# A change to a kernel

A Trainium2 kernel in raw Bass. Each change is traced through the code before it is run; then its result is given, and at the end why.

## The inputs

From the reference program:

~~~python
kernel_name = 'mk_adaln_ffn_d1_seqx_r4_5d9a81'
~~~

The reference program's inputs, by name, type and shape:

~~~text
x: float32 [32, 256, 256]
fside_BxSxS_0: float32 [32, 256, 256]
itok_B_18_1004: int32 [32]
L0_cond_Wq: float32 [256, 256]
L0_cond_bq: float32 [256]
L0_cond_Wk: float32 [256, 256]
L0_cond_bk: float32 [256]
L0_cond_Wv: float32 [256, 256]
L0_cond_bv: float32 [256]
L0_cond_Wo: float32 [256, 256]
L0_cond_bo: float32 [256]
L0_cond_b_prev: float32 [1, 1, 256]
L0_cond_b_self: float32 [1, 1, 256]
L0_ffn_wqkv: float32 [2, 256, 1536]
L0_ffn_q_scale: float32 [2, 64]
L0_ffn_k_scale: float32 [2, 64]
L0_ffn_wo: float32 [2, 512, 256]
L0_ffn_ln_g: float32 [2, 256]
L0_ffn_ln_b: float32 [2, 256]
L0_ffn_w1: float32 [2, 256, 1364]
L0_ffn_b1: float32 [2, 1364]
L0_ffn_w2: float32 [2, 682, 256]
L0_ffn_b2: float32 [2, 256]
~~~

## The kernel

This version passes the check below. Parts that the changes do not touch are left out, as marked.

~~~python
from contextlib import ExitStack
import numpy as np
import concourse.bass as bass
from concourse import mybir
F32 = mybir.dt.float32
BF16 = mybir.dt.bfloat16
I32 = mybir.dt.int32
ALU = mybir.AluOpType
ACT = mybir.ActivationFunctionType
AX_X = mybir.AxisListType.X
P = 128
N = 256
D = 256
KD = D // P
TILES = N // P
CH = 16
CDH = D // CH
VW = 32
C_SCALE = 1.0 / np.sqrt(CDH)
TERMS = 6
PACK = TERMS * CDH + 1
PARTS = 3
KPACK = PACK + PARTS
CPB = 8
GROUP = P // VW
GROUPS = CH // GROUP
LAG = 8
SOFT = 4
DEPTH = 2
FH = 8
FDH = 64
INNER = FH * FDH
HP = INNER // P
HID = int(D * 4 * 2 / 3)
HFULL = HID // P
HREST = HID - HFULL * P
HK = HFULL + 1
GREST = 64
LASTW = GREST + HREST
W1T = 2 * HFULL + 1
QK_SCALE = 8.0
NEG = -1.0e30
LN_EPS = 1e-5
NORM_FLOOR = 1e-24
C_IDENT = 0
C_MASK = C_IDENT + P
C_POS = C_MASK + 3 * P
C_COS = C_POS + N
C_SIN = C_COS + TILES * 2 * FDH
C_COLS = C_SIN + TILES * 2 * FDH
ACT_TURNS = (1, 3, 5, 7)
def rotate_steps(l):
    def project(t):
        return [("qk", (l, t, c)) for c in range(2)]
    return (project(0) + [("rotate", (l, 0)), ("combine", (l, 0))] + project(1)
            + [("rotate", (l, 1))] + [("turn", (l, 0, s)) for s in range(2)]
            + [("combine", (l, 1))] + [("turn", (l, 1, s)) for s in range(2)])
def attention_steps(l):
    steps = [("value_rows", (l, t)) for t in range(TILES)] + [("scores", (l, 0)), ("scores", (l, 1))]
    for p in range(HP):
        steps += [("normalize", (l, p)), ("turn_probs", (l, 2 * p)), ("turn_probs", (l, 2 * p + 1))]
        steps += [("scores", (l, p + 2))] if p + 2 < HP else []
        steps += [("weigh", (l, p))]
    return steps + [("out_proj", (l, m)) for m in range(KD)]
def attention_banks():
    uses = []
    for name, (l, n) in attention_steps(0):
        uses += [(name, 2 * n), (name, 2 * n + 1)] if name == "scores" else [(name, n)] if name != "normalize" else []
    return uses
def feed_forward_steps(l):
    return ([("mean", (l, 0)), ("variance", (l, 0))] + [("hidden", (l, f)) for f in range(HK)]
            + [("down", (l, m)) for m in range(KD)])
def head_steps():
    steps = []
    for u in range(CH + LAG + 2):
        if u < CH:
            steps.append(("score", u))
            if u % GROUP == GROUP - 1:
                steps.append(("split", u // GROUP))
        if u % GROUP == 1 and GROUP < u < CH + GROUP:
            steps.append(("turn_max", u // GROUP - 1))
        if LAG <= u < CH + LAG:
            steps.append(("prob", u - LAG))
        if u >= LAG + GROUP and (u - LAG) % GROUP == 1:
            steps.append(("value", (u - LAG) // GROUP - 1))
    return steps
CONDITION = ([("rows", 0), ("project", 0), ("part", 1), ("project", 1), ("project", 2), ("turn_q", 0), ("part", 0),
              ("project", 3), ("project", 4), ("own_key", 0)]
             + head_steps() + [("mix", n) for n in range(3)])
ROTATE = [rotate_steps(l) for l in range(DEPTH)]
ATTEND = [attention_steps(l) for l in range(DEPTH)]
FEED = [feed_forward_steps(0), feed_forward_steps(1) + [("finish", 0)]]
CONDITIONING = {name for name, n in CONDITION}
SCRATCH = 8192
ORDER = dict(
    PE=((57, 24, 27, 1),
        "SSARASNSSASASARSARSAANARRNNSAANNAANAASAARASSSRANAAASASSSANSAASSAARSARAANARRASRNAASRASSARNARRNASSAASA"
        "ARSSSAASSRASAANNSNNNSSNSSAASSARSAASSARSRNRARSRANSA"),
    DVE=((56, 22, 27, 1),
        "SRRRRAASASSASSASAANSARNARSRARNANSSNAAAAAASANNAASSSSAAAASAARASSSSAASNRRNARRRRARNAAAASSNASASAASAAAASAS"
        "SSAASASRAANNSANNASNAARNSAARSSSSRSRSRSRSSNRNNAASNSS"),
    Activation=((56, 24, 26, 0),
        "NASASSAAARSASANSAAARNNRAAAASARSSANRAANSNNSAASAASSSRSSASASSASSAARNAARSNARAARNRAASRANARASASSAAARSASAAS"
        "RSSRARSSANANNRNNRNSNSSSSNAAASSSSNAASAARASARSSRRRAS"),
# ... lines 105 to 108 left out
HEAD = dict(
    PE=(
# ... lines 111 to 113 left out
    DVE=(
# ... lines 115 to 117 left out
    Activation=(
        "AAAAAAAAAAAAAAAAAAAAAAAAAAAAAAAAAAAAAAAAAAAAAAAAAAAAAAAAAARAARRRRAAAARRARRRRAAAAAARAASAASSAAAAAAAAAA"
        "AAAAAAAAAAAASASAASSAASAASSAASASAAASSSSSAASSSSASANASRAANRAAAAARSRRSRRNRRAAAAAAASANNANRRANRNANAAAASAAS"
        "ASSNSAAAAASASASAASASRAASASSSSARARASAASSSRRASAAARSAAASARARSRAARARSR"),
# ... lines 122 to 126 left out
TAIL = dict(
    PE=(
        "SSRSSSSRSRSSRSRSNSSSSSSSRSSRNSNRSRRSNRNRNSNSNSNNRSSNSRSSSRRRNSNRSNNNNSNSRSSNSSSSSNSSRSRRNRSRSNSSSSSS"
        "NSSSSSNSNNNNSSNNSSSSSSSNRNRSRRRNNRRSRNRNRRNRSNSNSSSSSSSSSNSSSSSSSSSNSSNNNNNNNNNNN"),
    DVE=(
        "ASSSSSSSRSSSSSSSSSRRRSNSSRSSRSRRNRNRRRSNNNSNSRNRNRNSSSSSSRNRSRRRSNNSNSNSNNRSSSSSRSRSNNRSSNSSNSSSSSSS"
        "RNRSSSSSNNNNSNNSSSSSSSSRRSNNSSNNRNNRRRRRNNRRNSSNRSSRSSSSSSSNSSNSSSSSSNSSSNNNNNNNNNNN"),
    Activation=(
        "ASRNSSSSSSSSRSRRRSSSSSNSSSSSRSNRSRRSRNRNRSNNNNSSNSNRSSNRRRSSSRNNSRNSNNNNNSSSSSSSNSSRSRRSSSNRRRSSSSNS"
        "SSSSSSNNNNNNSSSSNSSSSSNSSNRNRRRRNNRRRSNRRSNRNRNNNSSSSSSSSSSSSSSSNSSSSSSSSNNNNNNNNNNN"),
# ... lines 137 to 141 left out
STREAMS = dict(
    A=[(0,) + step for step in CONDITION],
    R=[(1 + l,) + step for l in range(DEPTH) for step in ROTATE[l]],
    S=[(1 + l,) + step for l in range(DEPTH) for step in ATTEND[l]],
    N=[(1 + l,) + step for l in range(DEPTH) for step in FEED[l]])
def passes_of(engine):
    cuts, letters = ORDER[engine]
    lists = {}
    for letter, cut in zip(STREAMS, cuts):
        steps = STREAMS[letter]
        lists[letter] = [(lag + 1, name, n) for lag, name, n in steps[cut:]] + steps[:cut]
    return lists, letters
def body_of(engine):
    lists, letters = passes_of(engine)
    taken = {letter: iter(steps) for letter, steps in lists.items()}
    body = [next(taken[letter]) for letter in letters]
    assert len(body) == sum(len(steps) for steps in STREAMS.values())
    return body
def edge_of(engine, passes, letters, seqs):
    lists = passes_of(engine)[0]
    taken = {letter: [(i - lag, name, n) for i in passes for lag, name, n in steps if 0 <= i - lag < seqs]
             for letter, steps in lists.items()}
    assert sorted(letters) == sorted(letter for letter, steps in taken.items() for step in steps)
    taken = {letter: iter(steps) for letter, steps in taken.items()}
    return [next(taken[letter]) for letter in letters]
LAST = dict(PE=(0, "mix", 2), DVE=(0, "mix", 1), Activation=(0, "mix", 2), Pool=(0, "split", GROUPS - 1))
LAGS = 3
PER = dict(
    rows_loaded=32, res_loaded=16, out_stored=16,
    in_turned=2, in_copied_dve=1, in_copied_act=1,
    projected=5, biased=4, query_turned=1, self_product=1, self_score=TILES, self_floor=1,
    key_high=KD, query_high=1, key_rest=KD, query_rest=1, key_mid=1, query_mid=1, key_low=1, query_low=1,
    cq_placed=16 * TERMS, ck_placed=16 * (TERMS + 1),
    c_scored=CH, c_max=CH, c_shift=GROUPS, c_split=4 * GROUPS, m_turned=GROUPS, m_copied=GROUPS, m_loaded=16 * GROUPS,
    c_turned=CH, c_probs=CH, c_pv=CH, co_copied=GROUPS, co_turned=1, self_arg=1, self_prob=1, c_mix=5,
    attn_turned=1, attn_copied=1, cond_out=1, x_start=KD,
    out_turned=1, out_ready=1,
)
PER_LAYER = dict(
    qk=TILES * 2, qk_copied=TILES * 2, squared=TILES, v_out=TILES, v_copied=TILES,
    sum_squares=TILES, floored=TILES, inv_norm=TILES, rot_cos=TILES,
    rot_sin=TILES * 2, rotated=TILES, k_scaled=TILES,
    qk_turned=TILES * 2, q_ready=TILES, k_ready=TILES,
    scored=FH, masked=FH * 2, neg_max=HP, probs=FH * 2,
    inv_sum=HP, probs_scaled=FH * 2, p_turned=FH, p_copied_act=len(ACT_TURNS), p_copied_dve=FH - len(ACT_TURNS),
    pv=FH, o_copied=HP, wo_out=KD, x_attn=KD,
    x_added=1, mean=1, centered=1, dev_squared=1, dev_added=1, variance=1, std=1,
    rstd=1, normed=1, w1_out=HK, gelu=HK, geglu=HK,
    w2_out=KD, x_ffn=KD
)
def adaln_ffn_kernel(nc, x, side, lens, wq, bq, wk, bk, wv, bv, cwo, bo, b_prev, b_self,
                     wqkv, q_scale, k_scale, wo, ln_g, ln_b, w1, b1, w2, b2, consts, out,
                     seqs):
    with ExitStack() as ctx:
        def sb(name, shape, dt=F32):
            return ctx.enter_context(nc.sbuf_tensor(name, shape, dt))
        def sem(name):
            return ctx.enter_context(nc.semaphore(name))
        cst = sb("cst", [P, C_COS])
        ident = cst[:, C_IDENT:C_IDENT + P]
        mask = cst[:, C_MASK:C_MASK + 3 * P]
        pos = cst[:, C_POS:C_POS + N]
        ident_h = sb("ident_h", [P, P], BF16)
        ones = sb("ones", [P, P])
        mean_w = sb("mean_w", [P, P])
        cw_s = sb("cw_s", [P, KD, 3 * D])
        cwo_s = sb("cwo_s", [P, KD, D])
        bo_s = sb("bo_s", [P, KD])
        bias_x = sb("bias_x", [P, 2 * D])
        bias_f = sb("bias_f", [P, 3 * D])
        key_mask = sb("key_mask", [seqs, N], BF16)
        key_bias = sb("key_bias", [P, KD])
        wqkv_s = sb("wqkv_s", [P, DEPTH, KD, 3 * INNER])
        wo_s = sb("wo_s", [P, DEPTH, HP, D])
        w1_s = sb("w1_s", [P, DEPTH, KD, 2 * HID])
        w1_last = sb("w1_last", [P, DEPTH, KD, LASTW])
        w2_s = sb("w2_s", [P, DEPTH, HK, D])
        b1_s = sb("b1_s", [P, DEPTH, W1T])
        b2_s = sb("b2_s", [P, DEPTH, KD])
        ln_gs = sb("ln_gs", [P, DEPTH, KD])
# ... lines 222 to 234 left out
        def shifted(x):
            return x[:, :, :].rearrange("p k t -> p (k t)")[:, 1:1 + KD * N].rearrange("p (k t) -> p k t", k=KD)
        def by_dim(ap):
            return ap.rearrange("p (j b d) -> p b d j", j=CH // 2, b=2)
        def in_order(ap):
            return ap.rearrange("p (b d j) -> p b d j", j=CH // 2, b=2)
        class Area:
            def __init__(self, name, cols):
                self.ap, self.at, self.cols = sb(name, [P, cols]), 0, cols
            def take(self, cols):
                self.at += cols
                assert self.at <= self.cols, (self.at, self.cols)
                return self.ap[:, self.at - cols:self.at]
# ... lines 248 to 256 left out
        front.at = 0
# ... lines 258 to 263 left out
        front.at = max(front.at, end_first)
# ... lines 265 to 280 left out
        hn = feed.take(KD * N).rearrange("p (k t) -> p k t", k=KD)
        gate = feed.take(2 * N).rearrange("p (b t) -> p b t", b=2)
        hid = feed.take(HK * N).rearrange("p (k t) -> p k t", k=HK)
        c_self = sb("c_self", [P, TILES, CH])
        c_nself = sb("c_nself", [P, TILES, CH])
# ... lines 286 to 295 left out
        inv = sb("inv", [P, DEPTH, TILES, 2 * FH])
        f_mx = sb("f_mx", [P, DEPTH, TILES, FH])
        f_nb = sb("f_nb", [P, DEPTH, TILES, FH])
        f_sum = sb("f_sum", [P, DEPTH, TILES, FH])
        f_inv = sb("f_inv", [P, DEPTH, TILES, FH])
        area = attn.ap
        brow = area[:, 0:3 * D]
        bcol = area[:, 3 * D:3 * D + 4]
        bwide = area[:, 1024:1024 + 4 * P].rearrange("p (s k c) -> p s k c", s=2, k=KD)
        lens_i = area[0:seqs, 2048:2049].bitcast(I32)
        lens_f = area[0:seqs, 2200:2201]
        raw = area[:, 4096:4096 + KD * 2 * D].rearrange("p (k c) -> p k c", k=KD)
        qk_sc = area[:, 2304:2304 + DEPTH * 2 * FDH].rearrange("p (l s d) -> p l s d", l=DEPTH, s=2)
        b1_raw = area[:, 2600:2600 + DEPTH * W1T].rearrange("p (l c) -> p l c", l=DEPTH)
        turns = area[:, 3072:3072 + C_COLS - C_COS]
        ps = ctx.enter_context(nc.psum_tensor("ps", [P, 8, 512], F32))
        R0, T0, N0, C0 = 0, 1, 4, 6
        S = {name: sem(name) for name in PER}
        SL = [{name: sem(f"{name}_{l}") for name in PER_LAYER} for l in range(DEPTH)]
        cond_loaded = sem("cond_loaded")
        layers_loaded = sem("layers_loaded")
        setup_pool = sem("setup_pool")
        setup_wide = sem("setup_wide")
        setup_b = sem("setup_b")
        setup_layers = sem("setup_layers")
        setup_done = sem("setup_done")
        COND_LOADS = 12
        LAYER_LOADS = 12 * DEPTH + 3
        def upto(seq, name, n):
            return seq * (PER[name] if name in PER else PER_LAYER[name]) + n
        TURNING = [(name, n) for name, n in head_steps() if name in ("score", "turn_max", "prob", "value")]
        def c_bank(name, n):
            return C0 + TURNING.index((name, n)) % 2
        BANKS = attention_banks()
        def t_bank(name, n):
            return T0 + BANKS.index((name, n)) % 3
        def previous(l, seq):
            first = isinstance(seq, int) and seq <= 1 and l == 0
            if first:
                return (0, 0) if seq == 1 else None
            if l == 0:
                return 1, seq - 2
            if isinstance(seq, int) and seq == seqs - 1:
                return 1, seq - 1
            return 0, seq + 1
        def run(eng, engine, step, layers_setup):
            body = body_of(engine)
            steps = edge_of(engine, range(LAGS), HEAD[engine], seqs)
            for i in range(LAGS, seqs):
                steps += [(i - lag, name, n) for lag, name, n in body]
            steps += edge_of(engine, range(seqs, seqs + LAGS), TAIL[engine], seqs)
            for seq, name, n in steps:
                step(seq, name, n)
                if (seq, name, n) == LAST[engine]:
                    layers_setup()
        def copy_probs(eng, copy, seq, l, h):
            if h >= 4:
                eng.wait_ge(SL[l]["pv"], upto(seq, "pv", h - 3))
            eng.wait_ge(SL[l]["p_turned"], upto(seq, "p_turned", h + 1))
            copy(pT[:, h % 4, :], ps[:, t_bank("turn_probs", h), 0:3 * P]).then_inc(
                SL[l]["p_copied_act" if h in ACT_TURNS else "p_copied_dve"], 1)
        block = ctx.enter_context(nc.Block())
        @block.sync
        def _(sp):
            def load(dst, src, loaded, column=False):
                sp.dma_start(dst, src, allow_slow_non_contiguous=column).then_inc(loaded, 16)
            def row(v, width):
                return v.rearrange("(a n) -> a n", a=1).broadcast_to([P, width])
            def load_rows(seq):
                sp.dma_start(x_rows[:, :, :], x[bass.ds(seq, 1)].rearrange(
                    "b (t p) d -> p (b t) d", p=P)).then_inc(S["rows_loaded"], 16)
                sp.dma_start(f_rows[:, :, :], side[bass.ds(seq, 1)].rearrange(
                    "b (t p) d -> p (b t) d", p=P)).then_inc(S["rows_loaded"], 16)
            def load_residual(seq):
                sp.dma_start(res_rows[:, :, :], x[bass.ds(seq, 1)].rearrange(
                    "b (t p) d -> p (b t) d", p=P)).then_inc(S["res_loaded"], 16)
            load(cst[:, :], consts[:, 0:C_COS], cond_loaded)
            for i, w in enumerate((wq, wk, wv)):
                load((raw[:, :, 0:D], raw[:, :, D:2 * D], cw_s[:, :, 2 * D:3 * D])[i],
                     w.rearrange("(k p) n -> p k n", p=P), cond_loaded)
            load(cwo_s[:, :, :], cwo.rearrange("(k p) n -> p k n", p=P), cond_loaded)
            load(bo_s[:, :], bo.rearrange("(k p) -> p k", p=P), cond_loaded, True)
            for i, b in enumerate((bq, bk, bv)):
                load(brow[:, i * D:(i + 1) * D], row(b, D), cond_loaded)
            load(bcol[:, 0:2], b_prev.rearrange("a b (k p) -> p (a b k)", p=P), cond_loaded, True)
            load(bcol[:, 2:4], b_self.rearrange("a b (k p) -> p (a b k)", p=P), cond_loaded, True)
            load(lens_i, lens.rearrange("(p a) -> p a", a=1), cond_loaded, True)
            load_rows(0)
            load_residual(0)
            sp.wait_ge(setup_pool, 14)
            load(turns, consts[:, C_COS:C_COLS], layers_loaded)
            for l in range(DEPTH):
                load(wqkv_s[:, l], wqkv[l].rearrange("(k p) n -> p k n", p=P), layers_loaded)
                load(wo_s[:, l], wo[l].rearrange("(k p) n -> p k n", p=P), layers_loaded)
                load(w1_s[:, l], w1[l].rearrange("(k p) n -> p k n", p=P), layers_loaded)
                load(w2_s[:, l, 0:HFULL], w2[l, 0:HFULL * P].rearrange("(k p) n -> p k n", p=P), layers_loaded)
                load(w2_s[0:HREST, l, HFULL], w2[l, HFULL * P:HID], layers_loaded)
                load(b1_raw[:, l, 0:HFULL], b1[l, HID:HID + HFULL * P].rearrange("(k p) -> p k", p=P), layers_loaded, True)
                load(b1_raw[:, l, HFULL:2 * HFULL], b1[l, 0:HFULL * P].rearrange("(k p) -> p k", p=P), layers_loaded, True)
                load(b1_raw[0:HREST, l, W1T - 1:W1T],
                     b1[l, HFULL * P:HID].rearrange("(p a) -> p a", a=1), layers_loaded, True)
                load(b1_raw[GREST:LASTW, l, W1T - 1:W1T],
                     b1[l, HID + HFULL * P:2 * HID].rearrange("(p a) -> p a", a=1), layers_loaded, True)
                load(b2_s[:, l, :], b2[l].rearrange("(k p) -> p k", p=P), layers_loaded, True)
                load(ln_gs[:, l, :], ln_g[l].rearrange("(k p) -> p k", p=P), layers_loaded, True)
                load(ln_bs[:, l, :], ln_b[l].rearrange("(k p) -> p k", p=P), layers_loaded, True)
            for s, scales in enumerate((q_scale, k_scale)):
                load(qk_sc[:, :, s, :], scales.rearrange("(a l) d -> a l d", a=1).broadcast_to([P, DEPTH, FDH]), layers_loaded)
            def place(to, placed, made, s, part, seq, terms):
                sp.wait_ge(S[made], upto(seq, made, PER[made]))
                for m in terms:
                    sp.dma_start(to[m * CDH:(m + 1) * CDH, :, :], parts[:, s, part, :]).then_inc(S[placed], 16)
            def place_parts(seq):
                if seq > 0:
                    sp.wait_ge(S["c_turned"], upto(seq, "c_turned", 0))
                sp.dma_start(cKT[PACK - 1:PACK, :, :], key_mask[seq:seq + 1, :].rearrange("p (a t) -> p a t", a=1)
                             .broadcast_to([1, CH, N])).then_inc(S["ck_placed"], 16)
                place(cKT, "ck_placed", "key_high", 1, 0, seq, (0, 1, 5))
                place(cKT, "ck_placed", "key_mid", 1, 1, seq, (2, 3))
                place(cQT, "cq_placed", "query_high", 0, 0, seq, (0, 2, 4))
                place(cKT, "ck_placed", "key_low", 1, 2, seq, (4,))
                place(cQT, "cq_placed", "query_mid", 0, 1, seq, (1, 3))
                place(cQT, "cq_placed", "query_low", 0, 2, seq, (5,))
            def load_maxima(seq):
                for g in range(GROUPS):
                    sp.wait_ge(S["m_copied"], upto(seq, "m_copied", g + 1))
                    sp.dma_start(cQT[PACK:KPACK, GROUP * g:GROUP * (g + 1), :],
                                 m_rows[0:PARTS * GROUP, g, :]).then_inc(S["m_loaded"], 16)
            def store(seq):
                sp.wait_ge(S["out_ready"], upto(seq, "out_ready", 1))
                sp.dma_start(out[bass.ds(seq, 1)].rearrange("b (t p) d -> p (b t) d", p=P),
                             res_rows[:, :, :]).then_inc(S["out_stored"], 16)
                sp.wait_ge(S["out_stored"], upto(seq, "out_stored", 16))
            def next_rows(seq):
                sp.wait_ge(S["in_turned"], upto(seq, "in_turned", 2))
                load_rows(seq + 1)
# ... lines 432 to 443 left out
        def _(pool):
# ... lines 445 to 448 left out
            for one in (X_cond, X_attn[0], X_attn[1], X_ffn):
                nc.gpsimd.memset(one[:, :, 0:1], 0.0).then_inc(setup_pool, 1)
            nc.gpsimd.memset(hid[:, HFULL, :], 0.0).then_inc(setup_pool, 1)
            nc.gpsimd.memset(w2_s[:, :, HFULL, :], 0.0).then_inc(setup_pool, 1)
            nc.gpsimd.memset(cV[:, :, :, CDH:VW], 0.0).then_inc(setup_pool, 1)
            pool.wait_ge(setup_pool, 11)
# ... lines 455 to 460 left out
            def layers_setup():
                pool.wait_ge(setup_done, 2)
            def cond(seq, name, n):
                if name == "own_key":
                    pool.wait_ge(S["biased"], upto(seq, "biased", 2))
                    nc.gpsimd.tensor_tensor(prod[:, :, :], qk_c[:, :, 0:D], qk_c[:, :, D:2 * D],
                                            ALU.mult).then_inc(S["self_product"], 1)
                if name == "split":
                    g = n
                    unit = ones[:, 0:TILES * GROUP].rearrange("p (t j) -> p t j", t=TILES)
                    shift, rest_m = c_nb[:, :, GROUP * g:GROUP * (g + 1)], m_rest[:, :, GROUP * g:GROUP * (g + 1)]
                    pool.wait_ge(S["c_shift"], upto(seq, "c_shift", g + 1))
                    nc.gpsimd.tensor_tensor(m_parts[:, :, g, 0, :], shift, unit, ALU.mult).then_inc(S["c_split"], 1)
                    pool.wait_ge(S["c_split"], upto(seq, "c_split", 4 * g + 1))
                    nc.gpsimd.tensor_tensor(rest_m, shift, m_parts[:, :, g, 0, :],
                                            ALU.subtract).then_inc(S["c_split"], 1)
                    pool.wait_ge(S["c_split"], upto(seq, "c_split", 4 * g + 2))
                    nc.gpsimd.tensor_tensor(m_parts[:, :, g, 1, :], rest_m, unit, ALU.mult).then_inc(S["c_split"], 1)
                    pool.wait_ge(S["c_split"], upto(seq, "c_split", 4 * g + 3))
                    nc.gpsimd.tensor_tensor(m_parts[:, :, g, 2, :], rest_m, m_parts[:, :, g, 1, :],
# ... lines 481 to 486 left out
            def layer(seq, name, n):
# ... lines 488 to 494 left out
                elif name == "mean":
# ... lines 496 to 498 left out
                    if was:
                        pool.wait_ge(SL[was[0]]["normed"], upto(was[1], "normed", 1))
                    nc.gpsimd.tensor_tensor(xsum, both[:, 0, :], both[:, 1, :], ALU.add).then_inc(SL[l]["x_added"], 1)
                elif name == "variance":
                    pool.wait_ge(SL[l]["dev_squared"], upto(seq, "dev_squared", 1))
                    nc.gpsimd.tensor_tensor(hsum, hsq[:, 0, :], hsq[:, 1, :], ALU.add).then_inc(SL[l]["dev_added"], 1)
            def step(seq, name, n):
                (cond if name in CONDITIONING else layer)(seq, name, n)
            run(pool, "Pool", step, layers_setup)
        @block.scalar
        def _(act):
            act.wait_ge(setup_done, 1)
            def layers_setup():
                act.wait_ge(setup_done, 2)
# ... lines 513 to 554 left out
            def layer(seq, name, n):
# ... lines 556 to 593 left out
                elif name == "variance":
                    act.wait_ge(SL[l]["variance"], upto(seq, "variance", 1))
                    nc.scalar.activation(std_s, ps[:, N0 + 1, 0:N], ACT.Sqrt, bias=ln_eps[:, :]).then_inc(SL[l]["std"], 1)
                elif name == "hidden":
                    f = t
                    if f >= 2:
                        act.wait_ge(SL[l]["geglu"], upto(seq, "geglu", f - 1))
                    act.wait_ge(SL[l]["w1_out"], upto(seq, "w1_out", f + 1))
                    if f < HFULL:
                        nc.scalar.activation(gate[:, f % 2, :], ps[:, N0 + f % 2, 0:N], ACT.Gelu,
                                             bias=b1_s[:, l, f:f + 1]).then_inc(SL[l]["gelu"], 1)
                    else:
                        nc.scalar.activation(gate[0:HREST, f % 2, :], ps[GREST:LASTW, N0 + f % 2, 0:N], ACT.Gelu,
                                             bias=b1_s[GREST:LASTW, l, W1T - 1:W1T]).then_inc(SL[l]["gelu"], 1)
            def step(seq, name, n):
                (cond if name in CONDITIONING else layer)(seq, name, n)
            run(act, "Activation", step, layers_setup)
        @block.tensor
        def _(pe):
# ... lines 613 to 748 left out
            def free_bank(seq, name, n):
                at = TURNING.index((name, n))
                if at >= 2:
                    was, m = TURNING[at - 2]
                    if was == "score":
                        pe.wait_ge(S["c_max"], upto(seq, "c_max", m + 1))
                    elif was == "turn_max":
                        pe.wait_ge(S["m_copied"], upto(seq, "m_copied", m + 1))
                    elif was == "value":
                        pe.wait_ge(S["co_copied"], upto(seq, "co_copied", m + 1))
                    else:
                        pe.wait_ge(S["c_probs"], upto(seq, "c_probs", m + 1))
            def bank_free(seq, l, name, n):
                at = BANKS.index((name, n))
                if at >= 3:
                    was, m = BANKS[at - 3]
                    if was == "value_rows":
                        pe.wait_ge(SL[l]["v_copied"], upto(seq, "v_copied", m + 1))
                    elif was == "scores":
                        pe.wait_ge(SL[l]["masked"], upto(seq, "masked", 2 * m + 2))
                    elif was == "turn_probs":
                        probs_copied(seq, l, m)
                    elif was == "weigh":
                        pe.wait_ge(SL[l]["o_copied"], upto(seq, "o_copied", m + 1))
            def probs_copied(seq, l, h):
                name = "p_copied_act" if h in ACT_TURNS else "p_copied_dve"
                before = sum((g in ACT_TURNS) == (h in ACT_TURNS) for g in range(h))
                pe.wait_ge(SL[l][name], upto(seq, name, before + 1))
            def layer(seq, name, n):
# ... lines 778 to 857 left out
                elif name == "weigh":
# ... lines 859 to 862 left out
                    for k, lo, c in ((0, 0, 0), (1, P, N)):
                        for j in range(2):
                            r, h = FDH * j, 2 * p + j
                            last = mm(ps[r:r + FDH, t_bank(name, p), lo:N], v_s[:, k, h * FDH:(h + 1) * FDH],
                                      pT[:, h % 4, c:c + N - lo], start=(k == 0), stop=(k == 1))
                            if k == 1:
                                last.then_inc(SL[l]["pv"], 1)
                elif name == "out_proj":
# ... lines 871 to 873 left out
                    for h in range(HP):
                        last = mm(ps[:, t_bank(name, m), 0:N], wo_s[:, l, h, m * P:(m + 1) * P], oT[:, h, :],
                                  start=(h == 0), stop=(h == HP - 1))
                    last.then_inc(SL[l]["wo_out"], 1)
                elif name == "mean":
                    was = previous(l, seq)
                    if was and was[0] == 0:
                        pe.wait_ge(SL[0]["x_ffn"], upto(was[1], "x_ffn", KD))
                    elif was:
                        pe.wait_ge(S["out_ready"], upto(was[1], "out_ready", 1))
                    pe.wait_ge(SL[l]["x_added"], upto(seq, "x_added", 1))
                    mm(ps[:, N0, 0:N], mean_w[:, :], xsum, start=True, stop=True).then_inc(SL[l]["mean"], 1)
                elif name == "variance":
                    pe.wait_ge(SL[l]["dev_added"], upto(seq, "dev_added", 1))
                    mm(ps[:, N0 + 1, 0:N], mean_w[:, :], hsum, start=True, stop=True).then_inc(SL[l]["variance"], 1)
                elif name == "hidden":
                    f = t
                    if f == 0:
                        pe.wait_ge(SL[l]["normed"], upto(seq, "normed", 1))
                    if f >= 2:
                        pe.wait_ge(SL[l]["geglu"], upto(seq, "geglu", f - 1))
                    if f < HFULL:
                        for c, lo in enumerate((HID + f * P, f * P)):
                            for k in range(KD):
                                last = mm(ps[:, N0 + f % 2, c * N:(c + 1) * N], w1_s[:, l, k, lo:lo + P], hn[:, k, :],
                                          start=(k == 0), stop=(k == KD - 1))
                    else:
                        for k in range(KD):
                            last = mm(ps[0:LASTW, N0 + f % 2, 0:N], w1_last[:, l, k, :], hn[:, k, :],
                                      start=(k == 0), stop=(k == KD - 1))
                    last.then_inc(SL[l]["w1_out"], 1)
                elif name == "down":
                    m = t
                    for f in range(HK):
                        if m == 0 and f in (0, HFULL):
                            pe.wait_ge(SL[l]["geglu"], upto(seq, "geglu", HFULL if f == 0 else HK))
                        last = mm(ps[:, N0 + m, 0:N], w2_s[:, l, f, m * P:(m + 1) * P],
                                  hid[:, f, :], start=(f == 0), stop=(f == HK - 1))
                    last.then_inc(SL[l]["w2_out"], 1)
            def step(seq, name, n):
                (cond if name in CONDITIONING else layer)(seq, name, n)
            run(pe, "PE", step, layers_setup)
        @block.vector
        def _(dve):
            V = nc.vector
            dve.wait_ge(setup_pool, 14)
            dve.wait_ge(cond_loaded, 16 * COND_LOADS)
            for s in range(2):
                for k in range(KD):
                    V.tensor_scalar(bwide[:, s, k, :], ones[:, :], bcol[:, 2 * s + k:2 * s + k + 1], None,
                                    ALU.mult).then_inc(setup_wide, 1)
            for i in range(2):
                for k in range(KD):
                    V.tensor_copy(in_order(cw_s[:, k, i * D:(i + 1) * D]),
                                  by_dim(raw[:, k, i * D:(i + 1) * D])).then_inc(setup_wide, 1)
            dve.wait_ge(setup_b, 1)
            V.tensor_tensor(in_order(bias_x[:, 0:D]), in_order(ps[:, 0, 0:D]), by_dim(brow[:, D:2 * D]),
                            ALU.add).then_inc(setup_wide, 1)
            V.tensor_copy(bias_x[:, D:2 * D], brow[:, 2 * D:3 * D]).then_inc(setup_wide, 1)
            V.tensor_tensor(in_order(bias_f[:, D:2 * D]), in_order(ps[:, 1, 0:D]), by_dim(brow[:, D:2 * D]),
                            ALU.add).then_inc(setup_wide, 1)
            V.tensor_tensor(in_order(bias_f[:, 0:D]), in_order(ps[:, 2, 0:D]), by_dim(brow[:, 0:D]),
                            ALU.add).then_inc(setup_wide, 1)
            V.tensor_copy(bias_f[:, 2 * D:3 * D], brow[:, 2 * D:3 * D]).then_inc(setup_wide, 1)
            V.tensor_copy(ident_h[:, :], ident).then_inc(setup_wide, 1)
            V.tensor_copy(lens_f, lens_i).then_inc(setup_wide, 1)
            dve.wait_ge(setup_wide, 15)
            V.tensor_scalar(key_mask[:, :], pos[0:seqs, :], lens_f, NEG, ALU.is_ge, ALU.mult).then_inc(setup_wide, 1)
            dve.wait_ge(setup_b, 2)
            for b in range(KD):
# ... lines 944 to 946 left out
            def layers_setup():
                dve.wait_ge(layers_loaded, 16 * LAYER_LOADS)
                for l in range(DEPTH):
                    V.tensor_copy(w1_last[:, l, :, 0:HREST],
                                  w1_s[:, l, :, HFULL * P:HID]).then_inc(setup_layers, 1)
                    V.memset(w1_last[:, l, :, HREST:GREST], 0.0).then_inc(setup_layers, 1)
                    V.tensor_copy(w1_last[:, l, :, GREST:LASTW],
                                  w1_s[:, l, :, HID + HFULL * P:2 * HID]).then_inc(setup_layers, 1)
                for l in range(DEPTH):
                    for s in range(2):
                        V.tensor_tensor(
                            cos_t[:, l, :, s, :],
                            turns[:, 0:C_SIN - C_COS].rearrange("p (t s d) -> p t s d", t=TILES, s=2)[:, :, s, :],
                            qk_sc[:, l, s:s + 1, :].broadcast_to([P, TILES, FDH]),
                            ALU.mult).then_inc(setup_layers, 1)
                        for b in range(2):
                            lo, ot = b * FDH // 2, (1 - b) * FDH // 2
                            V.tensor_tensor(
# ... lines 965 to 967 left out
                                qk_sc[:, l, s:s + 1, ot:ot + FDH // 2].broadcast_to([P, TILES, FDH // 2]),
                                ALU.mult).then_inc(setup_layers, 1)
                made = 3 * DEPTH + 6 * DEPTH
                dve.wait_ge(setup_layers, made)
                dve.wait_ge(setup_b, 3)
                for l in range(DEPTH):
                    b_in = ps[:, 3, l * W1T:(l + 1) * W1T]
                    V.tensor_tensor(b1_s[:, l, 0:W1T - 1], b_in[:, 0:W1T - 1], b1_raw[:, l, 0:W1T - 1],
                                    ALU.add).then_inc(setup_layers, 1)
                    for lo, hi in ((0, HREST), (GREST, LASTW)):
                        V.tensor_tensor(b1_s[lo:hi, l, W1T - 1:W1T], b_in[lo:hi, W1T - 1:W1T],
                                        b1_raw[lo:hi, l, W1T - 1:W1T], ALU.add).then_inc(setup_layers, 1)
                    for k in range(KD):
                        V.tensor_scalar(w1_s[:, l, k, :], w1_s[:, l, k, :], ln_gs[:, l, k:k + 1], None,
                                        ALU.mult).then_inc(setup_layers, 1)
                        V.tensor_scalar(w1_last[:, l, k, :], w1_last[:, l, k, :], ln_gs[:, l, k:k + 1], None,
                                        ALU.mult).then_inc(setup_layers, 1)
                    made += 3 + 2 * KD
                dve.wait_ge(setup_layers, made)
                V.memset(spare[:, 0, 1:2], 0.0).then_inc(setup_done, 1)
            def heads(ap):
                return ap.rearrange("p (h d) -> p h d", d=CDH)
            def cond(seq, name, n):
# ... lines 991 to 994 left out
                elif name == "project":
# ... lines 996 to 999 left out
                    if n < 3:
                        V.tensor_tensor(qk_c[:, n - 1, :], bank, bias_f[:, 0:2 * D], ALU.add).then_inc(S["biased"], 1)
                    elif n == 3:
                        V.tensor_tensor(cV[:, :, :, 0:CDH], bank.rearrange("p (t h d) -> p t h d", t=TILES, d=CDH),
                                        bias_x[:, D:2 * D].rearrange("p (a h d) -> p a h d", a=1, d=CDH)
                                        .broadcast_to([P, TILES, CH, CDH]), ALU.add).then_inc(S["biased"], 1)
                    else:
                        V.tensor_tensor(cVf[:, :, :], bank.rearrange("p (t c) -> p t c", t=TILES),
                                        bias_f[:, 2 * D:3 * D].rearrange("p (a c) -> p a c", a=1)
                                        .broadcast_to([P, TILES, D]), ALU.add).then_inc(S["biased"], 1)
                elif name == "part":
                    if n == 1:
                        dve.wait_ge(S["key_high"], upto(seq, "key_high", KD))
                        for b in range(KD):
                            V.scalar_tensor_tensor(rest[:, 1, b * N:(b + 1) * N], ps[:, C0, b * N:(b + 1) * N],
                                                   key_bias[:, b:b + 1], parts[:, 1, 0, b * N:(b + 1) * N],
                                                   op0=ALU.add, op1=ALU.subtract).then_inc(S["key_rest"], 1)
                        dve.wait_ge(S["key_rest"], upto(seq, "key_rest", KD))
                        V.tensor_copy(parts[:, 1, 1, :], rest[:, 1, :]).then_inc(S["key_mid"], 1)
# ... lines 1019 to 1024 left out
                elif name == "own_key":
                    dve.wait_ge(S["self_product"], upto(seq, "self_product", 1))
                    for t in range(TILES):
                        V.tensor_reduce(c_self[:, t, :].rearrange("p (j b) -> p j b", b=2),
                                        prod[:, t, :].rearrange("p (b d j) -> p j b d", b=2, j=CH // 2), AX_X,
                                        ALU.add).then_inc(S["self_score"], 1)
                    dve.wait_ge(S["self_score"], upto(seq, "self_score", TILES))
                    V.tensor_scalar(c_nself[:, :, :], c_self[:, :, :], -1.0, None,
                                    ALU.mult).then_inc(S["self_floor"], 1)
                elif name == "score":
                    u = n
# ... lines 1036 to 1038 left out
                elif name == "split":
# ... lines 1040 to 1043 left out
                    V.scalar_tensor_tensor(c_nb[:, :, GROUP * g:GROUP * (g + 1)], c_mx[:, :, GROUP * g:GROUP * (g + 1)],
                                           -1.0, c_nself[:, :, GROUP * g:GROUP * (g + 1)],
                                           op0=ALU.mult, op1=ALU.min).then_inc(S["c_shift"], 1)
                    if g == GROUPS - 1:
                        dve.wait_ge(S["c_shift"], upto(seq, "c_shift", GROUPS))
                        V.tensor_tensor(c_arg[:, :, :], c_self[:, :, :], c_nb[:, :, :],
                                        ALU.add).then_inc(S["self_arg"], 1)
                elif name == "mix":
                    def wide(ap):
                        return ap.rearrange("p t (h a) -> p t h a", a=1).broadcast_to([P, TILES, CH, CDH])
                    def rows(ap):
                        return ap.rearrange("p (t h d) -> p t h d", t=TILES, d=CDH)
                    if n == 0:
                        o = ps[:, C0:C0 + 2, :].rearrange("p t (h d) -> p t h d", d=VW)
                        dve.wait_ge(S["self_prob"], upto(seq, "self_prob", 1))
                        V.tensor_tensor(rows(mix[:, 0, :]), cVf[:, :, :].rearrange("p t (h d) -> p t h d", d=CDH),
                                        wide(c_ps[:, :, :]), ALU.mult).then_inc(S["c_mix"], 1)
                        dve.wait_ge(S["co_turned"], upto(seq, "co_turned", 1))
                        V.tensor_tensor(c_den[:, :, :], o[:, :, :, CDH], c_ps[:, :, :],
                                        ALU.add).then_inc(S["c_mix"], 1)
                        dve.wait_ge(S["c_mix"], upto(seq, "c_mix", 2))
                        V.reciprocal(c_r[:, :, :], c_den[:, :, :]).then_inc(S["c_mix"], 1)
                        V.tensor_tensor(rows(mix[:, 1, :]), o[:, :, :, 0:CDH], rows(mix[:, 0, :]),
                                        ALU.add).then_inc(S["c_mix"], 1)
                        dve.wait_ge(S["c_mix"], upto(seq, "c_mix", 4))
                        V.tensor_tensor(attn_c[:, :, :].rearrange("p t (h d) -> p t h d", d=CDH),
                                        rows(mix[:, 1, :]), wide(c_r[:, :, :]), ALU.mult).then_inc(S["c_mix"], 1)
                    elif n == 1:
                        dve.wait_ge(S["attn_turned"], upto(seq, "attn_turned", 1))
                        V.tensor_copy(attn_T[:, :, :], ps[:, C0, :].rearrange("p (k t) -> p k t", k=KD)
                                      ).then_inc(S["attn_copied"], 1)
            def layer(seq, name, n):
                if name == "finish":
                    dve.wait_ge(S["res_loaded"], upto(seq, "res_loaded", 16))
                    dve.wait_ge(S["out_turned"], upto(seq, "out_turned", 1))
                    V.tensor_tensor(res_rows[:, :, :], ps[:, N0, :].rearrange("p (t d) -> p t d", t=TILES),
                                    res_rows[:, :, :], ALU.add).then_inc(S["out_ready"], 1)
                    return
                l, t = n[0:2]
                if name == "rotate":
# ... lines 1084 to 1087 left out
                    V.tensor_tensor(ra.rearrange("p (s h d) -> p s h d", s=2, h=FH), qk4,
                                    cos_t[:, l, t].rearrange("p s (a d) -> p s a d", a=1)
                                    .broadcast_to([P, 2, FH, FDH]), ALU.mult).then_inc(SL[l]["rot_cos"], 1)
                    dve.wait_ge(SL[l]["squared"], upto(seq, "squared", t + 1))
                    V.tensor_reduce(ssq[:, l, t, :], rot[t].rearrange("p (h d) -> p h d", d=FDH),
                                    AX_X, ALU.add).then_inc(SL[l]["sum_squares"], 1)
                    dve.wait_ge(SL[l]["sum_squares"], upto(seq, "sum_squares", t + 1))
                    V.tensor_scalar(ssq_f[:, l, t, :], ssq[:, l, t, :], NORM_FLOOR, None,
                                    ALU.max).then_inc(SL[l]["floored"], 1)
                    for s in range(2):
                        swapped = qk4[:, s].rearrange("p h (b d) -> p h b d", b=2)[:, :, ::-1, :]
                        V.tensor_tensor(
                            rot[t][:, s * INNER:(s + 1) * INNER].rearrange("p (h b d) -> p h b d", h=FH, b=2),
                            swapped, sin_t[:, l, t, s].rearrange("p (a b d) -> p a b d", a=1, b=2)
                            .broadcast_to([P, FH, 2, FDH // 2]), ALU.mult).then_inc(SL[l]["rot_sin"], 1)
                    dve.wait_ge(SL[l]["rot_sin"], upto(seq, "rot_sin", 2 * t + 2))
                    V.tensor_tensor(rot[t], ra, rot[t], ALU.add).then_inc(SL[l]["rotated"], 1)
                elif name == "combine":
                    dve.wait_ge(SL[l]["rotated"], upto(seq, "rotated", t + 1))
                    dve.wait_ge(SL[l]["inv_norm"], upto(seq, "inv_norm", t + 1))
                    k3 = rot[t][:, INNER:2 * INNER].rearrange("p (h d) -> p h d", d=FDH)
                    V.tensor_tensor(k3, k3, inv[:, l, t, FH:2 * FH].rearrange("p (h a) -> p h a", a=1)
                                    .broadcast_to([P, FH, FDH]), ALU.mult).then_inc(SL[l]["k_scaled"], 1)
                elif name == "scores":
                    p = t
# ... lines 1113 to 1121 left out
                    V.scalar_tensor_tensor(f_nb[:, l, :, 2 * p:2 * p + 2], f_mx[:, l, :, 2 * p:2 * p + 2], -1.0,
                                           inv[:, l, :, 2 * p:2 * p + 2], op0=ALU.mult,
                                           op1=ALU.mult).then_inc(SL[l]["neg_max"], 1)
                elif name == "normalize":
                    p = t
# ... lines 1127 to 1129 left out
                    for h in (2 * p, 2 * p + 1):
                        for q in range(TILES):
                            lo, hi = (0, P) if q == 0 else (P, 3 * P)
                            V.tensor_scalar(soft[:, h % SOFT, lo:hi], soft[:, h % SOFT, lo:hi],
                                            f_inv[:, l, q, h:h + 1], None, ALU.mult).then_inc(SL[l]["probs_scaled"], 1)
                elif name == "turn_probs" and t not in ACT_TURNS:
                    copy_probs(dve, V.tensor_copy, seq, l, t)
                elif name == "out_proj":
                    m = t
                    if m == 0 and not (isinstance(seq, int) and seq == 0):
                        if l == 0:
                            dve.wait_ge(SL[0]["x_ffn"], upto(seq, "x_ffn", 0))
                        else:
                            dve.wait_ge(S["out_turned"], upto(seq, "out_turned", 0))
                    dve.wait_ge(SL[l]["wo_out"], upto(seq, "wo_out", m + 1))
                    V.tensor_tensor(X_attn[l][:, m, 1:1 + N], ps[:, t_bank(name, m), 0:N], X_in[l][:, m, 1:1 + N],
                                    ALU.add).then_inc(SL[l]["x_attn"], 1)
                elif name == "mean":
                    dve.wait_ge(SL[l]["x_attn"], upto(seq, "x_attn", KD))
                    dve.wait_ge(SL[l]["mean"], upto(seq, "mean", 1))
                    V.tensor_tensor(hc[:, :, :], shifted(X_attn[l]),
                                    ps[:, N0:N0 + 1, 0:N].broadcast_to([P, KD, N]),
                                    ALU.subtract).then_inc(SL[l]["centered"], 1)
                elif name == "variance":
                    dve.wait_ge(SL[l]["std"], upto(seq, "std", 1))
                    V.reciprocal(rstd_s, std_s).then_inc(SL[l]["rstd"], 1)
                    dve.wait_ge(SL[l]["rstd"], upto(seq, "rstd", 1))
                    V.tensor_tensor(hn[:, :, :], hc[:, :, :],
                                    rstd_s.rearrange("p (a t) -> p a t", a=1).broadcast_to([P, KD, N]),
                                    ALU.mult).then_inc(SL[l]["normed"], 1)
                elif name == "hidden":
                    f = t
                    rows = P if f < HFULL else HREST
                    at = N if f < HFULL else 0
                    b_at = HFULL + f
                    dve.wait_ge(SL[l]["w1_out"], upto(seq, "w1_out", f + 1))
                    dve.wait_ge(SL[l]["gelu"], upto(seq, "gelu", f + 1))
                    V.scalar_tensor_tensor(hid[0:rows, f, :], ps[0:rows, N0 + f % 2, at:at + N],
                                           b1_s[0:rows, l, b_at:b_at + 1], gate[0:rows, f % 2, :],
                                           op0=ALU.add, op1=ALU.mult).then_inc(SL[l]["geglu"], 1)
                elif name == "down":
                    m = t
                    if l == 0 and m == 0 and not (isinstance(seq, int) and seq == 0):
                        dve.wait_ge(SL[1]["x_attn"], upto(seq, "x_attn", 0))
                    dve.wait_ge(SL[l]["w2_out"], upto(seq, "w2_out", m + 1))
                    V.scalar_tensor_tensor(X_out[l][:, m, 1:1 + N], ps[:, N0 + m, 0:N],
                                           b2_s[:, l, m:m + 1], X_attn[l][:, m, 1:1 + N], op0=ALU.add,
                                           op1=ALU.add).then_inc(SL[l]["x_ffn"], 1)
            def step(seq, name, n):
                (cond if name in CONDITIONING else layer)(seq, name, n)
            run(dve, "DVE", step, layers_setup)
def constants():
    f = np.float32
    half = np.arange(0, FDH, 2, dtype=f)
    inv_freq = (f(1.0) / (f(10000.0) ** (half / f(FDH)))).astype(f)
    t = np.arange(N, dtype=f)
    freqs = t[:, None] * inv_freq[None, :]
    freqs = np.concatenate([freqs, freqs], -1)
    base = (half + f(0.4 * FDH)) / f(1.4 * FDH)
    power = (t - N // 2) / f(64.0)
    scale = (base[None, :] ** power[:, None]).astype(f)
    scale = np.concatenate([scale, scale], -1)
    cos, sin = np.cos(freqs).astype(f), np.sin(freqs).astype(f)
    sign = np.concatenate([-np.ones(FDH // 2, f), np.ones(FDH // 2, f)])
    cos2 = np.stack([cos * scale * f(QK_SCALE), cos / scale], 1)
    sin2 = np.stack([sin * scale * sign * f(QK_SCALE), sin / scale * sign], 1)
    i = np.arange(P)
    own = np.where(i[:, None] < i[None, :], f(NEG), f(0))
    before = np.where(i[:, None] > i[None, :], f(NEG), f(0))
    def by_tile(a):
        return a.reshape(TILES, P, -1).transpose(1, 0, 2).reshape(P, -1)
# ... lines 1201 to 1203 left out
NAMES = ['x', 'fside_BxSxS_0', 'itok_B_18_1004', 'L0_cond_Wq', 'L0_cond_bq', 'L0_cond_Wk', 'L0_cond_bk',
# ... lines 1205 to 1207 left out
def kernel(**inputs):
    import concourse.bacc as bacc
    from concourse.bass_utils import run_bass_kernel_spmd
    nc = bacc.Bacc("TRN2", target_bir_lowering=False, num_devices=1, dynamic_dma_scratch_size=SCRATCH)
    arrays, args = {}, []
    for name in NAMES + ["constants"]:
        a = constants() if name == "constants" else np.ascontiguousarray(inputs[name])
        arrays[f"in_{name}"] = a
        args.append(nc.dram_tensor(f"in_{name}", a.shape, mybir.dt.from_np(a.dtype), kind="ExternalInput").ap())
    shape = arrays["in_x"].shape
    out = nc.dram_tensor("out", shape, F32, kind="ExternalOutput").ap()
# ... lines 1219 to 1222 left out
~~~

## The check

Each version is built for the chip and then run in the instruction-level simulator with its race detector on. The run must end, and the outputs must be finite and agree with the reference within bounds. A version can fail by a data race, a semaphore race, a deadlock, NaN or inf, wrong values, a read of memory that it has not written, or a refusal by the build. The simulator fills memory that was never written with NaN and refuses most reads of bytes that still belong to an earlier tile.

## Change 1, to the kernel above

~~~diff
--- before.py
+++ after.py
@@ -186,7 +186,7 @@
     inv_sum=HP, probs_scaled=FH * 2, p_turned=FH, p_copied_act=len(ACT_TURNS), p_copied_dve=FH - len(ACT_TURNS),
     pv=FH, o_copied=HP, wo_out=KD, x_attn=KD,
     x_added=1, mean=1, centered=1, dev_squared=1, dev_added=1, variance=1, std=1,
-    rstd=1, normed=1, w1_out=HK, gelu=HK, geglu=HK,
+    rstd=1, normed=1, w1_out=HK, gelu=HK, geglu=HK + 1,
     w2_out=KD, x_ffn=KD
 )
 def adaln_ffn_kernel(nc, x, side, lens, wq, bq, wk, bk, wv, bv, cwo, bo, b_prev, b_self,
@@ -320,7 +320,7 @@
         setup_layers = sem("setup_layers")
         setup_done = sem("setup_done")
         COND_LOADS = 12
-        LAYER_LOADS = 12 * DEPTH + 3
+        LAYER_LOADS = 13 * DEPTH + 3
         def upto(seq, name, n):
             return seq * (PER[name] if name in PER else PER_LAYER[name]) + n
         TURNING = [(name, n) for name, n in head_steps() if name in ("score", "turn_max", "prob", "value")]
@@ -389,7 +389,8 @@
                 load(wo_s[:, l], wo[l].rearrange("(k p) n -> p k n", p=P), layers_loaded)
                 load(w1_s[:, l], w1[l].rearrange("(k p) n -> p k n", p=P), layers_loaded)
                 load(w2_s[:, l, 0:HFULL], w2[l, 0:HFULL * P].rearrange("(k p) n -> p k n", p=P), layers_loaded)
-                load(w2_s[0:HREST, l, HFULL], w2[l, HFULL * P:HID], layers_loaded)
+                for m, lo in enumerate((0, GREST)):
+                    load(w2_s[lo:lo + HREST, l, HFULL, m * P:(m + 1) * P], w2[l, HFULL * P:HID, m * P:(m + 1) * P], layers_loaded)
                 load(b1_raw[:, l, 0:HFULL], b1[l, HID:HID + HFULL * P].rearrange("(k p) -> p k", p=P), layers_loaded, True)
                 load(b1_raw[:, l, HFULL:2 * HFULL], b1[l, 0:HFULL * P].rearrange("(k p) -> p k", p=P), layers_loaded, True)
                 load(b1_raw[0:HREST, l, W1T - 1:W1T],
@@ -904,12 +905,15 @@
                     last.then_inc(SL[l]["w1_out"], 1)
                 elif name == "down":
                     m = t
-                    for f in range(HK):
-                        if m == 0 and f in (0, HFULL):
-                            pe.wait_ge(SL[l]["geglu"], upto(seq, "geglu", HFULL if f == 0 else HK))
-                        last = mm(ps[:, N0 + m, 0:N], w2_s[:, l, f, m * P:(m + 1) * P],
-                                  hid[:, f, :], start=(f == 0), stop=(f == HK - 1))
-                    last.then_inc(SL[l]["w2_out"], 1)
+                    pe.wait_ge(SL[l]["geglu"], upto(seq, "geglu", HFULL if m == 0 else HK + 1))
+                    for f in range(HFULL):
+                        mm(ps[:, N0 + m, 0:N], w2_s[:, l, f, m * P:(m + 1) * P], hid[:, f, :],
+                           start=(f == 0), stop=False)
+                    if m == KD - 1:
+                        for j in range(KD):
+                            r = GREST * j
+                            mm(ps[:, N0 + j, 0:N], w2_s[r:r + GREST, l, HFULL, j * P:(j + 1) * P],
+                               hid[r:r + GREST, HFULL, :], start=False, stop=True).then_inc(SL[l]["w2_out"], 1)
             def step(seq, name, n):
                 (cond if name in CONDITIONING else layer)(seq, name, n)
             run(pe, "PE", step, layers_setup)
@@ -1164,9 +1168,10 @@
                     b_at = HFULL + f
                     dve.wait_ge(SL[l]["w1_out"], upto(seq, "w1_out", f + 1))
                     dve.wait_ge(SL[l]["gelu"], upto(seq, "gelu", f + 1))
-                    V.scalar_tensor_tensor(hid[0:rows, f, :], ps[0:rows, N0 + f % 2, at:at + N],
-                                           b1_s[0:rows, l, b_at:b_at + 1], gate[0:rows, f % 2, :],
-                                           op0=ALU.add, op1=ALU.mult).then_inc(SL[l]["geglu"], 1)
+                    for lo in (0,) if f < HFULL else (0, GREST):
+                        V.scalar_tensor_tensor(hid[lo:lo + rows, f, :], ps[0:rows, N0 + f % 2, at:at + N],
+                                               b1_s[0:rows, l, b_at:b_at + 1], gate[0:rows, f % 2, :],
+                                               op0=ALU.add, op1=ALU.mult).then_inc(SL[l]["geglu"], 1)
                 elif name == "down":
                     m = t
                     if l == 0 and m == 0 and not (isinstance(seq, int) and seq == 0):
~~~

### Trace

1. The diff, in order.
 - `geglu=HK + 1`: the per-sequence stride of semaphore `geglu` goes from 6 to 7.
 - `LAYER_LOADS = 13 * DEPTH + 3`: the threshold on `layers_loaded`.
 - The tail load of `w2_s[..., HFULL]` becomes two DMAs, at rows 0:42 (columns 0:128) and 64:106 (columns 128:256).
 - PE `down`: banks N0 and N0+1 (4 and 5). Five full matmuls per step, then both tail matmuls in step m=1, each on 64 rows. `w2_out` rises only there.
 - DVE `hidden`: the last f writes `hid` twice, at rows 0:42 and 64:106.

2. Sizes. HID = 682, HFULL = 5, HREST = 42, HK = 6, GREST = 64, LASTW = 106. The loads per layer were wqkv, wo, w1, w2, w2 tail, four b1, b2, ln_g and ln_b, which is 12. They are now 13, and turns plus two scales add 3. The total is 29 = 13*2+3, so the count matches.

3. Does each 64-row slice hold written bytes? `memset(w2_s[:, :, HFULL, :], 0.0)` and `memset(hid[:, HFULL, :], 0.0)` cover all 128 rows. SP waits for `setup_pool` 14 before the weight loads. For j=0, rows 0:42 are loaded and 42:64 are zero. For j=1, rows 64:106 are loaded with columns 128:256 and 106:128 are zero. The matmul reads `w2_s[r:r + GREST, l, HFULL, j * P:(j + 1) * P]`, the same columns. The products are those of the old K=128 tail, so the values match.

4. DVE operands. For lo=64 the output is `hid[64:106]`; the inputs are PSUM 0:42, `b1_s[0:42]` and `gate[0:42]`. Both non-scalar inputs start at partition 0 and only one is in PSUM. The Trainium skill's VectorE page ties its hang to two SBUF tensor inputs in different quadrants; here only `gate` is an SBUF tensor input. ScalarE in this kernel already moves data from partition 64 to 0. The operands are legal.

5. The `geglu` values for seq 0: f=0..4 give 1..5, f=5 gives 6 and 7. Waits at f>=2 ask for f-1, at most 4, so they are unaffected. `down` m=0 asks for 5: `hid` 0..4 are written and bank N0 was last read by f=4. `down` m=1 asks for 7: both tail copies are written and bank N0+1, last read by f=5, is free. For seq 1 the base is 7. The printed uses all go through `upto`. Gate slot 1 is reused only after PE has waited for 7.

6. Accumulation. Bank N0 starts at f=0 with `start=True` and stays open while N0+1 starts its own group. The Trainium skill's PSUM page says that a first matmul clears bits in its own bank only, so N0 keeps its bits. Streams A, R and S use banks 6-7, 0 and 1-3 by the printed constants; only N uses 4 and 5. The late `start=False` tail therefore adds correctly.

7. Row tiles. j=0 uses rows 0:64 into bank 4, and j=1 uses rows 64:128 into bank 5. The two row tiles go to different banks, which avoids the hazard between row tiles. The earlier matmul to bank 5 used the whole array, so it shares rows with j=1. DVE reads bank 4 after `w2_out` 1 while j=1 writes bank 5, with no conflict. j=1 gives 2 before bank 5 is read.

8. Can DVE `down` 0 now block something that PE needs before `down` 1? This is a new dependency, since PE runs other streams between the two. In the body, the N order starts at `variance` (cut 1), so the 8th and 9th N are `down` 0 and 1 of layer 0. For PE, `AAASASSSA` lies between them. DVE reaches its 8th N after 22 S steps, among them both layer-1 `out_proj` steps (S20, S21). Those wait for PE's S20 and S21, which lie after PE's 9th N (PE has about 19 S by then). DVE already needs PE beyond `down` 1 there. PE's new wait for 7 is met by DVE's 7th N, long before.

9. Body, layer 1: the 18th and 19th N. PE has about 38 S at its 19th N. DVE has 45 S before its 18th, including `out_proj` 1 of layer 0, which needs PE's S45. No cycle arises.

10. `TAIL`, first pass. PE has one S between its 8th and 9th N, S26, which is `normalize` 0 and has no use in `BANKS`; no PE branch for it is printed. Before it, `scores` 1 needs `masked` from DVE's S24, which precedes DVE's 8th N. For layer 1, PE has S36, one R, S37 and S38 between. S37 and S38 are `turn_probs` 4 and 5. They need `probs_scaled` from `normalize` 2, which is DVE's S36, done before its 18th N, and banks freed by `scores` 3 (`masked`), done at S34. The R step is `rotate` of layer 1, whose matmuls are separate `qk` steps.

11. `TAIL`, second pass. Layer 0's two `down` steps are adjacent in PE. For layer 1 there are nine S between them. After PE's second `down`, 9+2 = 11 S remain. Counting from the end, DVE has 2+6+3 = 11 S after its first `down`. PE therefore runs only S steps whose DVE counterparts are already done, and all R steps precede on both sides. This is tight but closes. In the last pass the N steps stand together at the end, with the pair adjacent.

12. `HEAD` for PE and DVE is left out, and so is `mm`. The same question cannot be traced there, and nothing printed points to a cycle.

13. Bank reuse after `down`. `mean` waits for `x_ffn` KD or `out_ready`, both after DVE read banks 4 and 5. The removed wait at f=HFULL, m=0 is replaced by the wait for 7 at m=1, ahead of both tail matmuls.

14. Weighing. Values, loads, counts and banks close. The riskiest new access is DVE's wait for `w2_out` 1, now raised only in PE's second `down`. The body and tail orders close it through DVE's earlier waits and S counts. A deadlock in the unseen head order is what remains possible. The forecast is a pass.

Verdict before the run: it passes the check (chance of passing: 83 in 100).

### Result

The version passed the check. It also gave the right result on a Trainium2 chip.

## Why change 1 passed

A near version failed with a data race:

~~~text
PsumBankConflict: PSUM bank conflict (core 0): Activation READ(ps) and the earlier PE WRITE(ps) both use PSUM bank 5, partitions 64-95, and nothing orders them: the earlier instruction is PE instruction #12706 and engine Activation is only synchronized with PE instructions through #12696.
Prior Instruction I-29397 :  PE Matmult out=[dt.float32@ps_set+2560:[[4096, 128], [1, 256]]] in=[dt.float32@feed_area_set+2560:[[4096, 128], [1, 256]], dt.float32@w2_s_set+128:[[3072, 128], [1, 128]]] start_tensor_calc=True stop_tensor_calc=False tile_size=(128, 128) tile_position=(0, 0) 
[cut]
~~~

From that version to this one:

~~~diff
--- before.py
+++ after.py
@@ -906,11 +906,9 @@
                 elif name == "down":
                     m = t
-                    if m == 0:
-                        pe.wait_ge(SL[l]["geglu"], upto(seq, "geglu", HFULL))
+                    pe.wait_ge(SL[l]["geglu"], upto(seq, "geglu", HFULL if m == 0 else HK + 1))
                     for f in range(HFULL):
                         mm(ps[:, N0 + m, 0:N], w2_s[:, l, f, m * P:(m + 1) * P], hid[:, f, :],
                            start=(f == 0), stop=False)
                     if m == KD - 1:
-                        pe.wait_ge(SL[l]["geglu"], upto(seq, "geglu", HK + 1))
                         for j in range(KD):
                             r = GREST * j
~~~

The easiest place to break is the step between `hidden` 5 and `down` 1. Both use bank 5: `N0 + f % 2` with f=5, and `N0 + m` with m=1. At f=5 Activation reads `ps[GREST:LASTW, N0 + f % 2, 0:N]`, and DVE then reads `ps[0:rows, ...]` twice.

The line that keeps this right is `pe.wait_ge(SL[l]["geglu"], upto(seq, "geglu", HFULL if m == 0 else HK + 1))`, which stands ahead of all matmuls of the step. Each DVE write of f=5 follows a wait for `gelu` 6, so `geglu` 7 proves that Activation's read and both DVE reads are finished.

The near version waited for 7 only after the five full matmuls of m=1. Its message shows such a matmul: `ps_set+2560` is 5*512, bank 5; `w2_s_set+128` is f=0, m=1; and `start_tensor_calc=True`. Activation's READ in partitions 64-95 is likely the gelu of f=5, since the message does not print that instruction. The rule that a bank and quadrant shared by two engines must be ordered comes from the message and the Trainium skill's PSUM page.

Before the change, the wait for `HK` inside m=0 preceded m=1 and gave the same protection.

The trace in hindsight. The forecast was right. Step 5 decided it: "`down` m=1 asks for 7: both tail copies are written and bank N0+1, last read by f=5, is free." It did not spell out that the reader includes Activation, covered through `gelu`.

The recounts agree: 29 loads, 22 S before DVE's 8th N, 45 before its 18th, and 11 S left on both sides in the late tail.

Step 14 ranked the delayed `w2_out` as the riskiest access; the near version broke at the bank 5 wait instead. Step 12 rested on left-out lines, `HEAD` for PE and DVE and `mm`; the result settles that no deadlock sits there. The chip run also gave the right result.

To carry over. When accumulation is split so that a bank's first matmuls come before its tail, check that the wait ahead of the first write, not only ahead of the tail, covers every engine that still reads that bank.
